# Zero-fill of the padding rows and bias row at start-up: which engine does it, and its semaphores

A Trainium2 kernel in raw Bass, reviewed for correctness before it was run.

## The reference

~~~python
import numpy as np
import jax
import jax.numpy as jnp
def _softmax(x, axis=-1):
    return jax.nn.softmax(x, axis=axis)
def _gelu(x):
    return jax.nn.gelu(x, approximate=True)
def _silu(x):
    return jax.nn.silu(x)
def _sigmoid(x):
    return jax.nn.sigmoid(x)
def _layernorm(x, axis=-1, eps=1e-05):
    m = jnp.mean(x, axis=axis, keepdims=True)
    v = jnp.var(x, axis=axis, keepdims=True)
    return (x - m) / jnp.sqrt(v + eps)
def _scatter_add(tgt, idx, src, axis=0):
    return tgt.at[idx].add(src)
def _segment_sum(src, seg, n):
    return jax.ops.segment_sum(src, seg, n)
kernel_name = 'mk_seq_preln_d1_jaxref_r8_5135a7'
def setup_inputs(seed: int=0):
    np.random.seed(seed)
    _w = jnp.asarray
    def _L0_attn_setup():
        import math
        import jax, jax.numpy as jnp
        import numpy as np
        B, L, D_MODEL = (2, 256, 128)
        N_HEAD, HEAD_DIM = (16, 64)
        ATT_SCALE = 1.0
        key = jax.random.key(seed)
        ks = jax.random.split(key, 6)
        HD = N_HEAD * HEAD_DIM
        def xavier(k, fan_in, fan_out):
            lim = math.sqrt(6.0 / (fan_in + fan_out))
            return jax.random.uniform(k, (fan_in, fan_out), jnp.float32, -lim, lim)
        return {'x': jax.random.normal(ks[0], (B, L, D_MODEL), jnp.float32), 'Wq': xavier(ks[1], D_MODEL, HD), 'bq': jnp.zeros((HD,), jnp.float32), 'Wk': xavier(ks[2], D_MODEL, HD), 'bk': jnp.zeros((HD,), jnp.float32), 'Wv': xavier(ks[3], D_MODEL, HD), 'bv': jnp.zeros((HD,), jnp.float32), 'Wo': xavier(ks[4], HD, D_MODEL), 'bo': jax.random.uniform(ks[5], (D_MODEL,), jnp.float32, -1.0 / math.sqrt(HD), 1.0 / math.sqrt(HD))}
    _L0_attn_in = _L0_attn_setup()
    def _L0_ffn_setup():
        import jax, jax.numpy as jnp
        import numpy as np
        BLOCK = 16
        _GRID = jnp.array([0.0, 0.5, 1.0, 1.5, 2.0, 3.0, 4.0, 6.0], dtype=jnp.float32)
        _MID = jnp.array([0.25, 0.75, 1.25, 1.75, 2.5, 3.5, 5.0], dtype=jnp.float32)
        def fp4_quant_dequant(x):
            shape = x.shape
            xb = x.reshape(shape[:-1] + (shape[-1] // BLOCK, BLOCK))
            scale = jnp.max(jnp.abs(xb), axis=-1, keepdims=True) / 6.0
            scale = jnp.maximum(scale, jnp.float32(1e-12))
            xn = xb / scale
            idx = jnp.searchsorted(_MID, jnp.abs(xn))
            q = _GRID[idx] * jnp.sign(xn) * scale
            return q.reshape(shape)
        def fp4_linear(x, w):
            xq = fp4_quant_dequant(x)
            wq = fp4_quant_dequant(w)
            return jnp.einsum('bsk,nk->bsn', xq, wq)
        key = jax.random.key(seed)
        k1, k2, k3, k4 = jax.random.split(key, 4)
        H, I = (128, 352)
        x = jax.random.normal(k1, (4, 512, H), dtype=jnp.float32)
        w_gate = jax.random.normal(k2, (I, H), dtype=jnp.float32) * 0.02
        w_up = jax.random.normal(k3, (I, H), dtype=jnp.float32) * 0.02
        w_down = jax.random.normal(k4, (H, I), dtype=jnp.float32) * 0.02
        return {'x': x, 'w_gate': w_gate, 'w_up': w_up, 'w_down': w_down}
    _L0_ffn_in = _L0_ffn_setup()
    _d = {'L0_attn_x': _L0_attn_in['x'], 'L0_attn_Wq': _L0_attn_in['Wq'], 'L0_attn_bq': _L0_attn_in['bq'], 'L0_attn_Wk': _L0_attn_in['Wk'], 'L0_attn_bk': _L0_attn_in['bk'], 'L0_attn_Wv': _L0_attn_in['Wv'], 'L0_attn_bv': _L0_attn_in['bv'], 'L0_attn_Wo': _L0_attn_in['Wo'], 'L0_attn_bo': _L0_attn_in['bo'], 'L0_ffn_w_gate': _L0_ffn_in['w_gate'], 'L0_ffn_w_up': _L0_ffn_in['w_up'], 'L0_ffn_w_down': _L0_ffn_in['w_down']}
    _x0 = _d['L0_attn_x']
    _d['L0_attn_x'] = jax.random.normal(jax.random.fold_in(jax.random.key(seed), 1), (32, 256, 128), dtype=_x0.dtype)
    del _x0
    return _d
def reference(L0_attn_x, L0_attn_Wq, L0_attn_bq, L0_attn_Wk, L0_attn_bk, L0_attn_Wv, L0_attn_bv, L0_attn_Wo, L0_attn_bo, L0_ffn_w_gate, L0_ffn_w_up, L0_ffn_w_down):
    def _L0_attn_ref(x, Wq, bq, Wk, bk, Wv, bv, Wo, bo):
        import math
        import jax, jax.numpy as jnp
        import numpy as np
        B, L, D_MODEL = (2, 256, 128)
        N_HEAD, HEAD_DIM = (16, 64)
        ATT_SCALE = 1.0
        b, l, _ = x.shape
        q = (x @ Wq + bq).reshape(b, l, N_HEAD, HEAD_DIM)
        k = (x @ Wk + bk).reshape(b, l, N_HEAD, HEAD_DIM)
        v = (x @ Wv + bv).reshape(b, l, N_HEAD, HEAD_DIM)
        scale = 1.0 / math.sqrt(HEAD_DIM ** ATT_SCALE)
        scores = jnp.einsum('blhd,bmhd->bhlm', q, k) * scale
        attn = jnp.einsum('bhlm,bmhd->blhd', scores, v)
        out = attn.reshape(b, l, N_HEAD * HEAD_DIM) @ Wo + bo
        return out
    def _L0_ffn_ref(x, w_gate, w_up, w_down):
        import jax, jax.numpy as jnp
        import numpy as np
        BLOCK = 16
        _GRID = jnp.array([0.0, 0.5, 1.0, 1.5, 2.0, 3.0, 4.0, 6.0], dtype=jnp.float32)
        _MID = jnp.array([0.25, 0.75, 1.25, 1.75, 2.5, 3.5, 5.0], dtype=jnp.float32)
        def fp4_quant_dequant(x):
            shape = x.shape
            xb = x.reshape(shape[:-1] + (shape[-1] // BLOCK, BLOCK))
            scale = jnp.max(jnp.abs(xb), axis=-1, keepdims=True) / 6.0
            scale = jnp.maximum(scale, jnp.float32(1e-12))
            xn = xb / scale
            idx = jnp.searchsorted(_MID, jnp.abs(xn))
            q = _GRID[idx] * jnp.sign(xn) * scale
            return q.reshape(shape)
        def fp4_linear(x, w):
            xq = fp4_quant_dequant(x)
            wq = fp4_quant_dequant(w)
            return jnp.einsum('bsk,nk->bsn', xq, wq)
        gate = fp4_linear(x, w_gate)
        y = fp4_linear(x, w_up)
        h = jax.nn.silu(gate) * y
        return fp4_linear(h, w_down)
    x = L0_attn_x
    x = x + _L0_attn_ref(_layernorm(x, axis=-1), L0_attn_Wq, L0_attn_bq, L0_attn_Wk, L0_attn_bk, L0_attn_Wv, L0_attn_bv, L0_attn_Wo, L0_attn_bo)
    x = x + _L0_ffn_ref(_layernorm(x, axis=-1), L0_ffn_w_gate, L0_ffn_w_up, L0_ffn_w_down)
    return x
_drawn_inputs = setup_inputs
def setup_inputs(seed=0):
    import zlib
    import numpy as np
    out = dict(_drawn_inputs(seed))
    spreads = {'L0_attn_bq': (0.0, 0.1), 'L0_attn_bk': (0.0, 0.1), 'L0_attn_bv': (0.0, 0.1)}
    factors = {'L0_attn_bo': 8.0, 'L0_ffn_w_gate': 8.0, 'L0_ffn_w_up': 8.0, 'L0_ffn_w_down': 8.0}
    for name, (base, spread) in spreads.items():
        noise = np.random.default_rng([zlib.crc32(name.encode()), seed]).standard_normal(out[name].shape)
        drawn = base * np.exp(spread * noise) if base else spread * noise
        out[name] = jnp.asarray(drawn.astype(out[name].dtype))
    for name, factor in factors.items():
        out[name] = (out[name] * factor).astype(out[name].dtype)
    return out
~~~

## The kernel before

This version failed with a data race:

~~~text
RaceCondition: Serialization hazard (Pool instruction with Q7 core 6 writing SBUF partitions 96-111 then Pool instruction with Q7 core 0 writing SBUF partitions 96-111): the earlier instruction is Pool instruction #6 and engine Pool is only synchronized with Pool instructions through #4 when the current instruction issues; two Q7 cores both reading, or both writing, the same 16 SBUF partitions at the same time can corrupt data and hang the Pool engine (seen on trn2 hardware). Make the Pool engine wait for the earlier instruction's completion before it issues the current one.
Earlier instruction:
I-99 :  PL Memset out=[dt.float32@bo_row_set:[[128, 128], [1, 128]]] mode=Const constant=0  update:S[zeroed]++1
Current instruction:
I-100 :  PL Memset out=[dt.float32@ffn_in_set+107776:[[1120, 32], [1, 128]]] mode=Const constant=0  update:S[zeroed]++1
~~~

~~~python
from contextlib import ExitStack
import numpy as np
import concourse.bass as bass
from concourse import mybir
P = 128
EPS = 1e-5
BLOCK = 16
MAXQ = 6.0
FLOOR = 1e-12
TIES_DOWN = 1.0 - 2.0**-22
C0 = float(341 * 2**14)
C2_ROOT = float(np.sqrt(2.0**22 / 6.0))
HEAD_DIM = 64
ALU = mybir.AluOpType
ACT = mybir.ActivationFunctionType
F32 = mybir.dt.float32
F32R = mybir.dt.float32r
BF16 = mybir.dt.bfloat16
AX_X = mybir.AxisListType.X
def preln_block(nc, x, Wq, bq, Wk, bk, Wv, bv, Wo, bo, w_gate, w_up, w_down, out):
    NB, L, D = x.shape
    HD = Wq.shape[1]
    F = w_gate.shape[0]
    T = L // P
    NP = HD // P
    H = HD // HEAD_DIM
    NC = H // 4
    assert D == P and T == 2 and F <= 3 * P and F % BLOCK == 0 and NB % 2 == 0
    XW = T * D
    HW = T * F
    TAIL = F - P
    GT = (F + P - 1) // P
    LAST = F - (GT - 1) * P
    DOWN = 2 * GT * P
    WN = DOWN + F
    HEADS = [8 * g + 2 * k + r for g in range(H // 8) for r in range(2) for k in range(4)]
    SCALE = float(HEAD_DIM) ** -0.5
    x_v = x.rearrange("b (p t) d -> p b (t d)", t=T)
    out_v = out.rearrange("b (p t) d -> b p (t d)", t=T)
    with ExitStack() as ctx:
        def sb(name, shape, dt=F32):
            return ctx.enter_context(nc.sbuf_tensor(name, shape, dt))
        def ps(name):
            return ctx.enter_context(nc.psum_tensor(name, [P, 512], F32))
        def sem(name):
            return ctx.enter_context(nc.semaphore(name))
        ident = sb("ident", [P, P])
        wqkv_in = [sb(f"w{n}_in", [P, HD]) for n in "qkv"]
        wo_in = sb("wo_in", [P, NP, D])
        bias_in = sb("bias_in", [3 * NP, P])
        bias_T = sb("bias_T", [P, 3 * NP])
        wT = [sb(f"w{n}_T", [P, NP, P]) for n in "qkv"]
        wTc = [sb(f"w{n}_Tc", [P, NP, P]) for n in "qkv"]
        A_T = sb("A_T", [P, H, P])
        B_hi = sb("B_hi", [P, H * D], F32R)
        B_lo = sb("B_lo", [P, H * D], F32R)
        bo_row = sb("bo_row", [P, D])
        ffn_in = sb("ffn_in", [P, WN])
        ffn_y = sb("ffn_y", [P, WN])
        ffn_sq = sb("ffn_sq", [P, WN], BF16)
        ffn_u = sb("ffn_u", [P, WN])
        ffn_q = sb("ffn_q", [P, WN])
        ffn_tail = sb("ffn_tail", [P, P])
        ffn_sc = sb("ffn_sc", [P, 4, WN // BLOCK])
        wg_T = sb("wg_T", [P, F])
        wu_T = sb("wu_T", [P, F])
        wd_T = sb("wd_T", [P, 3, D])
        x_all = sb("x_all", [P, NB, XW])
        half = sb("half", [P, T])
        eps = sb("eps", [P, T])
        stat1 = sb("stat1", [P, T, 6])
        mv1 = sb("mv1", [P, T, 2])
        var1 = sb("var1", [P, T])
        rstd1 = sb("rstd1", [P, T])
        xa = [sb(f"xa{s}", [P, T, D]) for s in range(2)]
        xa_T = sb("xa_T", [P, XW])
        xa_T2 = sb("xa_T2", [P, XW])
        xa_Ts = [xa_T, xa_T2]
        G_hi = sb("G_hi", [P, D], F32R)
        G_lo = sb("G_lo", [P, D], F32R)
        GB = sb("GB", [P, NC, 512])
        M_sb = sb("M_sb", [P, D])
        x1 = [sb(f"x1_{s}", [P, XW]) for s in range(2)]
        stat2 = sb("stat2", [P, T, 6])
        mv2 = sb("mv2", [P, T, 2])
        var2 = sb("var2", [P, T])
        rstd2 = sb("rstd2", [P, T])
        xn = sb("xn", [P, XW])
        xsc = sb("xsc", [P, 4, XW // BLOCK])
        xy = sb("xy", [P, XW])
        xsq = sb("xsq", [P, XW], BF16)
        xu = sb("xu", [P, XW])
        xq = sb("xq", [P, XW])
        xz = sb("xz", [P, XW])
        xz_T = sb("xz_T", [P, XW])
        silu = sb("silu", [P, T, F])
        h = sb("h", [P, HW])
        hsc = sb("hsc", [P, 4, HW // BLOCK])
        hy = sb("hy", [P, HW])
        hsq = sb("hsq", [P, HW], BF16)
        hu = sb("hu", [P, HW])
        hq = sb("hq", [P, HW])
        hz = sb("hz", [P, HW])
        hz_T = sb("hz_T", [P, T, 3 * P])
        out_sb = [sb(f"out{s}", [P, XW]) for s in range(2)]
        ps_gb = [ps("ps_gb0"), ps("ps_gb1")]
        ps_x = ps("ps_x")
        ps_m = ps("ps_m")
        ps_gate = ps("ps_gate")
        ps_up = ps("ps_up")
        ps_h = [ps("ps_h0"), ps("ps_h1")]
        X_T, GRAM = slice(0, XW), slice(XW, XW + D)
        M_, O_ = slice(0, D), slice(D, D + XW)
        s_wattn, s_wffn, s_misc = sem("w_attn_in"), sem("w_ffn_in"), sem("bias_in_s")
        s_x0, s_xrest, s_bo = sem("x_first_in"), sem("x_rest_in"), sem("bo_in")
        s_zero, s_eye0, s_eye = sem("zeroed"), sem("eye_zeroed"), sem("eye_ready")
        s_wtp, s_wts, s_wtc, s_bT = sem("wT_psum"), sem("wT_copied"), sem("wT_centred"), sem("bias_T_s")
        s_abp, s_as, s_bhi, s_blo = sem("AB_psum"), sem("A_copied"), sem("B_hi_copied"), sem("B_lo_copied")
        s_fq, s_fsq, s_fz, s_ftp, s_fts = (sem("ffn_quant_step"), sem("ffn_sq_ready"), sem("ffn_z_ready"),
                                           sem("ffn_T_psum"), sem("ffn_T_copied"))
        s_ones = sem("ones_set")
        s_st1, s_mv1, s_var1, s_rs1, s_xa = (sem("stat1_ready"), sem("mv1_ready"), sem("var1_ready"),
                                             sem("rstd1_ready"), sem("xa_ready"))
        s_gram, s_ghi, s_glo, s_xaT = sem("gram_psum"), sem("G_hi_ready"), sem("G_lo_ready"), sem("xa_T_ready")
        s_gbp, s_gbs, s_mp, s_ms = sem("GB_psum"), sem("GB_ready"), sem("M_psum"), sem("M_ready")
        s_o, s_x1 = sem("O_psum"), sem("x1_ready")
        s_st2, s_mv2, s_var2, s_rs2, s_xn = (sem("stat2_ready"), sem("mv2_ready"), sem("var2_ready"),
                                             sem("rstd2_ready"), sem("xn_ready"))
        s_xq, s_xy, s_xsq, s_xz = sem("x_quant_step"), sem("xy_ready"), sem("xsq_ready"), sem("xz_ready")
        s_zTp, s_zT = sem("xz_T_psum"), sem("xz_T_ready")
        s_gu, s_silu, s_h = sem("gate_up_psum"), sem("silu_ready"), sem("h_ready")
        s_hq, s_hy, s_hsq, s_hz = sem("h_quant_step"), sem("hy_ready"), sem("hsq_ready"), sem("hz_ready")
        s_hTp, s_hT, s_dn = sem("hz_T_psum"), sem("hz_T_ready"), sem("down_psum")
        s_out, s_stored = sem("out_ready"), [sem("out0_stored"), sem("out1_stored")]
        def after(eng, s, n, per=1, k=None):
            if isinstance(n, int) and n < 0:
                return
            eng.wait_ge(s, n * per + (per if k is None else k))
        def have(n):
            return not isinstance(n, int) or 0 <= n < NB
        def blocks(ap):
            return ap.rearrange("p (n b) -> p n b", b=BLOCK)
        def per_block(ap, width):
            return ap.unsqueeze(2).to_broadcast([P, width // BLOCK, BLOCK])
        def pipeline(eng, body):
            body(0, 0)
            body(1, 1)
            with eng.Fori(2, NB - 2, 2) as i:
                body(i, 0)
                body(i + 1, 1)
            for i in range(NB - 2, NB + 2):
                body(i, i % 2)
        block = ctx.enter_context(nc.Block())
        @block.sync
        def _(sp):
            sp.dma_start(x_all[:, 0:2, :], x_v[:, 0:2, :]).then_inc(s_x0, 16)
            for w, W in zip(wqkv_in, (Wq, Wk, Wv)):
                sp.dma_start(w[:, :], W).then_inc(s_wattn, 16)
            sp.dma_start(wo_in[:, :, :], Wo.rearrange("(c p) n -> p c n", p=P)).then_inc(s_wattn, 16)
            for n, b in enumerate((bq, bk, bv)):
                sp.dma_start(bias_in[n * NP:(n + 1) * NP, :], b.rearrange("(c p) -> c p", p=P)).then_inc(s_misc, 16)
            sp.dma_start(x_all[:, 2:NB, :], x_v[:, 2:NB, :]).then_inc(s_xrest, 16)
            sp.wait_ge(s_zero, 1)
            sp.dma_start(bo_row[P - 1:P, :], bo.rearrange("(a d) -> a d", a=1)).then_inc(s_bo, 16)
            def step(i, s):
                b = i - 2
                if have(b):
                    after(sp, s_out, b)
                    sp.dma_start(out_v[b], out_sb[s][:, :]).then_inc(s_stored[s], 16)
            pipeline(sp, step)
            for s in range(2):
                sp.wait_ge(s_stored[s], 16 * NB // 2)
        @block.gpsimd
        def _(pool):
            nc.gpsimd.memset(ident[:, :], 0.0).then_inc(s_eye0, 1)
            nc.gpsimd.memset(bo_row[:, :], 0.0).then_inc(s_zero, 1)
            nc.gpsimd.memset(ffn_in[LAST:P, (GT - 1) * P:GT * P], 0.0).then_inc(s_zero, 1)
            nc.gpsimd.memset(ffn_in[LAST:P, (2 * GT - 1) * P:2 * GT * P], 0.0).then_inc(s_zero, 1)
            nc.gpsimd.memset(ffn_tail[:, 0:P - LAST], 0.0).then_inc(s_zero, 1)
            nc.gpsimd.memset(half[:, :], -0.5).then_inc(s_zero, 1)
            nc.gpsimd.memset(eps[:, :], EPS).then_inc(s_zero, 1)
            for s in range(2):
                nc.gpsimd.memset(xa[s][:, :, D - 1:D], 1.0).then_inc(s_ones, 1)
            pool.wait_ge(s_eye0, 1)
            nc.gpsimd.affine_select(out=ident[:, :], in_=ident[:, :], compare_op=ALU.not_equal, fill=1.0, base=0,
                                    pattern=[[-1, P]], channel_multiplier=1).then_inc(s_eye, 1)
            pool.wait_ge(s_zero, 6)
            def rstd(b, mv, var, rs, s_mv, s_var, s_rs):
                after(pool, s_mv, b, T)
                nc.gpsimd.tensor_tensor(var[:, :], mv[:, :, 1], eps[:, :], ALU.add).then_inc(s_var, 1)
                after(pool, s_var, b)
                nc.gpsimd.tensor_tensor(rs[:, :], var[:, :], half[:, :], ALU.pow).then_inc(s_rs, 1)
            rstd(0, mv1, var1, rstd1, s_mv1, s_var1, s_rs1)
            def step(i, s):
                if have(i - 1):
                    rstd(i - 1, mv2, var2, rstd2, s_mv2, s_var2, s_rs2)
                if have(i + 1):
                    rstd(i + 1, mv1, var1, rstd1, s_mv1, s_var1, s_rs1)
            pipeline(pool, step)
        @block.scalar
        def _(act):
            for n, W in enumerate((w_gate, w_up)):
                full = (GT - 1) * P
                act.dma_start(ffn_in[:, n * GT * P:n * GT * P + full].rearrange("p (c k) -> p c k", k=P),
                              W[0:full, :].rearrange("(c p) k -> p c k", p=P)).then_inc(s_wffn, 16)
                act.dma_start(ffn_in[0:LAST, n * GT * P + full:(n + 1) * GT * P], W[full:F, :]).then_inc(s_wffn, 16)
            act.dma_start(ffn_in[:, DOWN:WN], w_down).then_inc(s_wffn, 16)
            for n in range(3):
                for c in range(2):
                    act.wait_ge(s_wtp, 2 * n + c + 1)
                    nc.scalar.copy(wT[n][:, 4 * c:4 * c + 4, :].rearrange("p a b -> p (a b)"),
                                   ps_gb[c][:, :]).then_inc(s_wts, 1)
            act.wait_ge(s_wtp, 7)
            nc.scalar.copy(bias_T[:, :], ps_x[:, 0:3 * NP]).then_inc(s_bT, 1)
            act.wait_ge(s_fq, 4)
            nc.scalar.activation(ffn_sq[:, :], ffn_y[:, :], ACT.Square, scale=C2_ROOT).then_inc(s_fsq, 1)
            for g in range(NC):
                act.wait_ge(s_abp, g + 1)
                nc.scalar.activation(A_T[:, 4 * g:4 * g + 4, :].rearrange("p a b -> p (a b)"),
                                     [ps_gate, ps_up][g % 2][:, :], ACT.Copy, scale=SCALE).then_inc(s_as, 1)
            for g in range(NC):
                act.wait_ge(s_abp, NC + g + 1)
                nc.scalar.copy(B_hi[:, 512 * g:512 * g + 512], ps_h[g % 2][:, :]).then_inc(s_bhi, 1)
            act.wait_ge(s_ftp, 1)
            nc.scalar.copy(wg_T[:, :], ps_gate[:, 0:F]).then_inc(s_fts, 1)
            act.wait_ge(s_ftp, 2)
            nc.scalar.copy(wu_T[:, :], ps_up[:, 0:F]).then_inc(s_fts, 1)
            act.wait_ge(s_ftp, 3)
            nc.scalar.copy(wd_T[:, :, :].rearrange("p a b -> p (a b)"), ps_m[:, 0:3 * P]).then_inc(s_fts, 1)
            def gb_copy(i, c):
                after(act, s_gbp, i, NC, c + 1)
                nc.scalar.copy(GB[:, c, :], ps_gb[c % 2][:, :]).then_inc(s_gbs, 1)
            def step(i, s):
                if have(i):
                    after(act, s_gram, i)
                    nc.scalar.copy(G_hi[:, :], ps_x[:, GRAM]).then_inc(s_ghi, 1)
                    nc.scalar.copy(xa_Ts[s][:, :], ps_x[:, X_T]).then_inc(s_xaT, 1)
                    gb_copy(i, 0)
                    gb_copy(i, 1)
                if have(i - 2):
                    after(act, s_hy, i - 2)
                    nc.scalar.activation(hsq[:, :], hy[:, :], ACT.Square, scale=C2_ROOT).then_inc(s_hsq, 1)
                if have(i):
                    gb_copy(i, 2)
                    gb_copy(i, 3)
                if have(i - 1):
                    after(act, s_xy, i - 1)
                    nc.scalar.activation(xsq[:, :], xy[:, :], ACT.Square, scale=C2_ROOT).then_inc(s_xsq, 1)
                if have(i - 2):
                    for t in range(T):
                        after(act, s_hTp, i - 2, T, t + 1)
                        nc.scalar.copy(hz_T[:, t, :], ps_h[t][:, 0:3 * P]).then_inc(s_hT, 1)
                if have(i - 1):
                    after(act, s_zTp, i - 1)
                    nc.scalar.copy(xz_T[:, :], ps_x[:, X_T]).then_inc(s_zT, 1)
                    for t in range(T):
                        after(act, s_gu, i - 1, 2 * T, 2 * t + 1)
                        after(act, s_h, i - 2, T)
                        nc.scalar.activation(silu[:, t, :], ps_gate[:, 0:F], ACT.Silu).then_inc(s_silu, 1)
            pipeline(act, step)
        @block.vector
        def _(dve):
            def ln_stats(b, src, stat, s_st, s_rs):
                after(dve, s_rs, b - 1)
                for t in range(T):
                    nc.vector.bn_stats(stat[:, t, :], src[:, t * D:(t + 1) * D]).then_inc(s_st, 1)
            def ln_aggr(stat, mv, s_mv):
                for t in range(T):
                    nc.vector.bn_aggr(mv[:, t, :], stat[:, t, :]).then_inc(s_mv, 1)
            def x_of(b):
                return x_all[:, b, :] if isinstance(b, int) else x_all[:, bass.ds(b, 1), :].rearrange("p a w -> p (a w)")
            def ln1_stats(b):
                ln_stats(b, x_of(b), stat1, s_st1, s_rs1)
            def ln1_apply(b, s):
                after(dve, s_rs1, b)
                after(dve, s_gram, b - 2)
                for t in range(T):
                    nc.vector.tensor_scalar(xa[s][:, t, 0:D - 1], x_of(b)[:, t * D:(t + 1) * D - 1], mv1[:, t, 0:1],
                                            rstd1[:, t:t + 1], ALU.subtract, ALU.mult).then_inc(s_xa, 1)
            def q_max(sc, src, s_q):
                nc.vector.tensor_reduce(sc[:, 0, :], blocks(src), AX_X, ALU.max,
                                        apply_absolute_value=True).then_inc(s_q, 1)
            def q_scale(sc, s_q, b):
                after(dve, s_q, b, 5, 1)
                nc.vector.tensor_scalar(sc[:, 1, :], sc[:, 0, :], 1.0 / MAXQ, FLOOR, ALU.mult, ALU.max).then_inc(s_q, 1)
            def q_recip(sc, s_q, b):
                after(dve, s_q, b, 5, 2)
                nc.vector.reciprocal(sc[:, 2, :], sc[:, 1, :]).then_inc(s_q, 1)
            def q_div(sc, src, y, width, s_q, s_y, b):
                after(dve, s_q, b, 5, 3)
                nc.vector.scalar_tensor_tensor(out=blocks(y), in0=blocks(src), scalar=TIES_DOWN,
                                               in1=per_block(sc[:, 2, :], width), op0=ALU.mult,
                                               op1=ALU.mult).then_inc(s_y, 1)
            def q_u(sq, y, u, s_q, b):
                nc.vector.scalar_tensor_tensor(out=u, in0=sq, scalar=C0, in1=y, op0=ALU.add,
                                               op1=ALU.subtract).then_inc(s_q, 1)
            def q_q(sq, u, q, s_q, b):
                after(dve, s_q, b, 5, 4)
                nc.vector.scalar_tensor_tensor(out=q, in0=sq, scalar=C0, in1=u, op0=ALU.add,
                                               op1=ALU.subtract).then_inc(s_q, 1)
            def q_z(sc, q, z, width, s_q, s_z, b):
                after(dve, s_q, b, 5, 5)
                nc.vector.tensor_tensor(blocks(z), blocks(q), per_block(sc[:, 1, :], width), ALU.mult).then_inc(s_z, 1)
            dve.wait_ge(s_x0, 16)
            ln1_stats(0)
            after(dve, s_st1, 0, T)
            ln_aggr(stat1, mv1, s_mv1)
            dve.wait_ge(s_ones, 2)
            ln1_apply(0, 0)
            dve.wait_ge(s_zero, 6)
            dve.wait_ge(s_wffn, 80)
            q_max(ffn_sc, ffn_in[:, :], s_fq)
            q_scale(ffn_sc, s_fq, 0)
            q_recip(ffn_sc, s_fq, 0)
            dve.wait_ge(s_fq, 3)
            nc.vector.scalar_tensor_tensor(out=blocks(ffn_y[:, :]), in0=blocks(ffn_in[:, :]), scalar=TIES_DOWN,
                                           in1=per_block(ffn_sc[:, 2, :], WN), op0=ALU.mult,
                                           op1=ALU.mult).then_inc(s_fq, 1)
            dve.wait_ge(s_fsq, 1)
            nc.vector.scalar_tensor_tensor(out=ffn_u[:, :], in0=ffn_sq[:, :], scalar=C0, in1=ffn_y[:, :], op0=ALU.add,
                                           op1=ALU.subtract).then_inc(s_fq, 1)
            dve.wait_ge(s_fq, 5)
            nc.vector.scalar_tensor_tensor(out=ffn_q[:, :], in0=ffn_sq[:, :], scalar=C0, in1=ffn_u[:, :], op0=ALU.add,
                                           op1=ALU.subtract).then_inc(s_fq, 1)
            dve.wait_ge(s_fq, 6)
            nc.vector.tensor_tensor(blocks(ffn_y[:, :]), blocks(ffn_q[:, :]), per_block(ffn_sc[:, 1, :], WN),
                                    ALU.mult).then_inc(s_fz, 1)
            dve.wait_ge(s_fz, 1)
            nc.vector.tensor_copy(ffn_tail[:, P - LAST:P], ffn_y[:, DOWN + (GT - 1) * P:WN]).then_inc(s_fz, 1)
            dve.wait_ge(s_bT, 1)
            for n in range(3):
                dve.wait_ge(s_wts, 2 * n + 2)
                nc.vector.tensor_tensor(wTc[n][:, :, 0:P - 1], wT[n][:, :, 0:P - 1],
                                        wT[n][:, :, P - 1:P].to_broadcast([P, NP, P - 1]),
                                        ALU.subtract).then_inc(s_wtc, 1)
                nc.vector.tensor_copy(wTc[n][:, :, P - 1:P],
                                      bias_T[:, n * NP:(n + 1) * NP].unsqueeze(2)).then_inc(s_wtc, 1)
            for g in range(NC):
                dve.wait_ge(s_bhi, g + 1)
                nc.vector.tensor_tensor(B_lo[:, 512 * g:512 * g + 512], ps_h[g % 2][:, :],
                                        B_hi[:, 512 * g:512 * g + 512].bitcast(F32), ALU.subtract).then_inc(s_blo, 1)
            dve.wait_ge(s_bo, 16)
            dve.wait_ge(s_xrest, 16)
            def step(i, s):
                X, HB = i - 1, i - 2
                x1x, x1h = x1[1 - s], x1[s]
                if have(i):
                    after(dve, s_ghi, i)
                    nc.vector.tensor_tensor(G_lo[:, :], ps_x[:, GRAM], G_hi[:, :].bitcast(F32),
                                            ALU.subtract).then_inc(s_glo, 1)
                if have(HB):
                    after(dve, s_h, HB, T)
                    q_max(hsc, h[:, :], s_hq)
                if have(X):
                    after(dve, s_o, X)
                    nc.vector.tensor_tensor(x1x[:, :], ps_m[:, O_], x_of(X), ALU.add).then_inc(s_x1, 1)
                if have(HB):
                    q_scale(hsc, s_hq, HB)
                if have(X):
                    after(dve, s_x1, X)
                    ln_stats(X, x1x, stat2, s_st2, s_rs2)
                    after(dve, s_st2, X, T)
                if have(HB):
                    q_recip(hsc, s_hq, HB)
                if have(X):
                    ln_aggr(stat2, mv2, s_mv2)
                if have(HB):
                    q_div(hsc, h[:, :], hy[:, :], HW, s_hq, s_hy, HB)
                if have(X):
                    after(dve, s_rs2, X)
                    for t in range(T):
                        nc.vector.tensor_scalar(xn[:, t * D:(t + 1) * D], x1x[:, t * D:(t + 1) * D], mv2[:, t, 0:1],
                                                rstd2[:, t:t + 1], ALU.subtract, ALU.mult).then_inc(s_xn, 1)
                    after(dve, s_xn, X, T)
                    q_max(xsc, xn[:, :], s_xq)
                if have(HB):
                    after(dve, s_hsq, HB)
                    q_u(hsq[:, :], hy[:, :], hu[:, :], s_hq, HB)
                if have(X):
                    q_scale(xsc, s_xq, X)
                    q_recip(xsc, s_xq, X)
                if have(HB):
                    q_q(hsq[:, :], hu[:, :], hq[:, :], s_hq, HB)
                if have(X):
                    q_div(xsc, xn[:, :], xy[:, :], XW, s_xq, s_xy, X)
                if have(HB):
                    q_z(hsc, hq[:, :], hz[:, :], HW, s_hq, s_hz, HB)
                if have(X):
                    after(dve, s_xsq, X)
                    q_u(xsq[:, :], xy[:, :], xu[:, :], s_xq, X)
                if have(i + 1):
                    ln1_stats(i + 1)
                    after(dve, s_st1, i + 1, T)
                if have(X):
                    q_q(xsq[:, :], xu[:, :], xq[:, :], s_xq, X)
                if have(i + 1):
                    ln_aggr(stat1, mv1, s_mv1)
                if have(X):
                    q_z(xsc, xq[:, :], xz[:, :], XW, s_xq, s_xz, X)
                if have(i + 1):
                    ln1_apply(i + 1, 1 - s)
                for t in range(T):
                    if have(X):
                        after(dve, s_silu, X, T, t + 1)
                        after(dve, s_gu, X, 2 * T, 2 * t + 2)
                        nc.vector.tensor_tensor(h[:, t * F:(t + 1) * F], ps_up[:, 0:F], silu[:, t, :],
                                                ALU.mult).then_inc(s_h, 1)
                    if t == 0 and have(HB):
                        after(dve, s_dn, HB)
                        if not isinstance(i, int) or i >= 4:
                            dve.wait_ge(s_stored[s], (i - 2 - s) * 8)
                        nc.vector.tensor_tensor(out_sb[s][:, :], ps_h[0][:, 0:XW], x1h[:, :], ALU.add).then_inc(s_out, 1)
                    if t == 0 and have(i):
                        after(dve, s_mp, i)
                        nc.vector.tensor_tensor(M_sb[:, :], ps_m[:, M_], bo_row[:, :], ALU.add).then_inc(s_ms, 1)
            pipeline(dve, step)
        @block.tensor
        def _(pe):
            pe.wait_ge(s_eye, 1)
            pe.wait_ge(s_wattn, 64)
            for n in range(3):
                for c in range(2):
                    if n:
                        pe.wait_ge(s_wts, 2 * (n - 1) + c + 1)
                    for k in range(4):
                        j = 4 * c + k
                        last = nc.tensor.transpose(ps_gb[c][:, k * P:(k + 1) * P], wqkv_in[n][:, j * P:(j + 1) * P],
                                                   ident[:, :])
                    last.then_inc(s_wtp, 1)
            pe.wait_ge(s_misc, 48)
            nc.tensor.transpose(ps_x[:, 0:3 * NP], bias_in[:, :], ident[0:3 * NP, 0:3 * NP]).then_inc(s_wtp, 1)
            pe.wait_ge(s_wtc, 6)
            for g in range(NC):
                if g >= 2:
                    pe.wait_ge(s_as, g - 1)
                for k in range(4):
                    hd = HEADS[4 * g + k]
                    r = slice(HEAD_DIM * (hd % 2), HEAD_DIM * (hd % 2) + HEAD_DIM)
                    last = nc.tensor.matmul([ps_gate, ps_up][g % 2][:, k * P:(k + 1) * P], wTc[1][r, hd // 2, :],
                                            wTc[0][r, hd // 2, :], start=True, stop=True)
                last.then_inc(s_abp, 1)
            for g in range(NC):
                if g >= 2:
                    pe.wait_ge(s_blo, g - 1)
                for k in range(4):
                    hd = HEADS[4 * g + k]
                    r = slice(HEAD_DIM * (hd % 2), HEAD_DIM * (hd % 2) + HEAD_DIM)
                    last = nc.tensor.matmul(ps_h[g % 2][:, k * P:(k + 1) * P], wTc[2][r, hd // 2, :],
                                            wo_in[r, hd // 2, :], start=True, stop=True)
                last.then_inc(s_abp, 1)
            pe.wait_ge(s_fz, 2)
            pe.wait_ge(s_as, NC)
            for n, bank in enumerate((ps_gate, ps_up)):
                for k in range(GT):
                    at = (n * GT + k) * P
                    last = nc.tensor.transpose(bank[:, k * P:(k + 1) * P], ffn_y[:, at:at + P], ident[:, :])
                last.then_inc(s_ftp, 1)
            for k in range(3):
                src = ffn_y[:, DOWN + k * P:DOWN + (k + 1) * P] if k < 2 else ffn_tail[:, :]
                last = nc.tensor.transpose(ps_m[:, k * P:(k + 1) * P], src, ident[:, :])
            last.then_inc(s_ftp, 1)
            pe.wait_ge(s_fts, 3)
            pe.wait_ge(s_blo, NC)
            pe.wait_ge(s_bT, 1)
            def gram(i, s):
                after(pe, s_xa, i, T)
                after(pe, s_zT, i - 2)
                for t in range(T):
                    nc.tensor.transpose(ps_x[:, t * P:(t + 1) * P], xa[s][:, t, :], ident[:, :])
                for t in range(T):
                    last = nc.tensor.matmul(ps_x[:, GRAM], xa[s][:, t, :], xa[s][:, t, :], start=(t == 0),
                                            stop=(t == T - 1))
                last.then_inc(s_gram, 1)
            def attn_out(b, s):
                after(pe, s_ms, b)
                for t in range(T):
                    last = nc.tensor.matmul(ps_m[:, D + t * D:D + (t + 1) * D], xa_Ts[s][:, t * P:(t + 1) * P],
                                            M_sb[:, :], start=True, stop=True)
                last.then_inc(s_o, 1)
            def gb(i, c):
                if c == 0:
                    after(pe, s_ghi, i)
                if c < 2:
                    after(pe, s_gbs, i - 1, NC, c + 3)
                else:
                    after(pe, s_gbs, i, NC, c - 1)
                cols = slice(512 * c, 512 * c + 512)
                nc.tensor.matmul(ps_gb[c % 2][:, :], G_hi[:, :], B_hi[:, cols], start=True, stop=False)
                nc.tensor.matmul(ps_gb[c % 2][:, :], G_hi[:, :], B_lo[:, cols], start=False, stop=False)
                if c == 0:
                    after(pe, s_glo, i)
                nc.tensor.matmul(ps_gb[c % 2][:, :], G_lo[:, :], B_hi[:, cols], start=False,
                                 stop=True).then_inc(s_gbp, 1)
            def m_sum(i, c):
                if c == 0:
                    after(pe, s_x1, i - 1)
                after(pe, s_gbs, i, NC, c + 1)
                for k in range(4):
                    first, last = c == 0 and k == 0, c == NC - 1 and k == 3
                    mm = nc.tensor.matmul(ps_m[:, M_], A_T[:, 4 * c + k, :], GB[:, c, k * D:(k + 1) * D], start=first,
                                          stop=last)
                if last:
                    mm.then_inc(s_mp, 1)
            def gate_up(b, t):
                if t == 0:
                    after(pe, s_zT, b)
                    after(pe, s_h, b - 1, T)
                else:
                    after(pe, s_h, b, T, t)
                z = xz_T[:, t * P:(t + 1) * P]
                nc.tensor.matmul(ps_gate[:, 0:F], z, wg_T[:, :], start=True, stop=True).then_inc(s_gu, 1)
                nc.tensor.matmul(ps_up[:, 0:F], z, wu_T[:, :], start=True, stop=True).then_inc(s_gu, 1)
            def h_transposes(b):
                after(pe, s_hz, b)
                after(pe, s_out, b - 1)
                for t in range(T):
                    for k, at in enumerate((0, P, F - P)):
                        last = nc.tensor.transpose(ps_h[t][:, k * P:(k + 1) * P], hz[:, t * F + at:t * F + at + P],
                                                   ident[:, :])
                    last.then_inc(s_hTp, 1)
            def down(b):
                after(pe, s_hT, b, T)
                for t in range(T):
                    for k in range(3):
                        last = nc.tensor.matmul(ps_h[0][:, t * D:(t + 1) * D], hz_T[:, t, k * P:(k + 1) * P],
                                                wd_T[:, k, :], start=(k == 0), stop=(k == 2))
                last.then_inc(s_dn, 1)
            def step(i, s):
                X, HB = i - 1, i - 2
                if have(i):
                    gram(i, s)
                if have(X):
                    attn_out(X, 1 - s)
                if have(i):
                    gb(i, 0)
                    gb(i, 1)
                    m_sum(i, 0)
                    gb(i, 2)
                    m_sum(i, 1)
                    gb(i, 3)
                    m_sum(i, 2)
                if have(HB):
                    h_transposes(HB)
                if have(i):
                    m_sum(i, 3)
                if have(X):
                    after(pe, s_xz, X)
                    if have(i):
                        after(pe, s_glo, i)
                        after(pe, s_xaT, i)
                    for t in range(T):
                        last = nc.tensor.transpose(ps_x[:, t * P:(t + 1) * P], xz[:, t * P:(t + 1) * P], ident[:, :])
                    last.then_inc(s_zTp, 1)
                    gate_up(X, 0)
                if have(HB):
                    down(HB)
                if have(X):
                    gate_up(X, 1)
            pipeline(pe, step)
_INS = ["L0_attn_x", "L0_attn_Wq", "L0_attn_bq", "L0_attn_Wk", "L0_attn_bk", "L0_attn_Wv", "L0_attn_bv", "L0_attn_Wo",
        "L0_attn_bo", "L0_ffn_w_gate", "L0_ffn_w_up", "L0_ffn_w_down"]
def kernel(**inputs):
    import concourse.bacc as bacc
    from concourse.bass_utils import run_bass_kernel_spmd
    nc = bacc.Bacc("TRN2", target_bir_lowering=False, num_devices=1)
    arrays, args = {}, []
    for name in _INS:
        a = np.ascontiguousarray(inputs[name])
        arrays[f"in_{name}_dram"] = a
        args.append(nc.dram_tensor(f"in_{name}_dram", a.shape, mybir.dt.from_np(a.dtype), kind="ExternalInput").ap())
    shape = inputs["L0_attn_x"].shape
    args.append(nc.dram_tensor("out_0_dram", shape, F32, kind="ExternalOutput").ap())
    preln_block(nc, *args)
    r = run_bass_kernel_spmd(nc, [arrays], core_ids=[0])
    return r.results[0]["out_0_dram"]
~~~

## The change

The two zero-fills of `ffn_in` rows 96 to 127 move from Pool to the Vector engine. Every Pool instruction then starts at partition 0, and each Q7 core stays on its own sixteen partitions. The Vector engine counts its two fills on a new semaphore and waits for them before the weight quantisation reads `ffn_in`. The `bo_row` fill gets its own semaphore for the bias DMA, and the shared Pool count drops from six to three.

~~~diff
--- before.py
+++ after.py
@@ -117,9 +117,9 @@
         s_wtp, s_wts, s_wtc, s_bT = sem("wT_psum"), sem("wT_copied"), sem("wT_centred"), sem("bias_T_s")
         s_abp, s_as, s_bhi, s_blo = sem("AB_psum"), sem("A_copied"), sem("B_hi_copied"), sem("B_lo_copied")
         s_fq, s_fsq, s_fz, s_ftp, s_fts = (sem("ffn_quant_step"), sem("ffn_sq_ready"), sem("ffn_z_ready"),
                                            sem("ffn_T_psum"), sem("ffn_T_copied"))
-        s_ones = sem("ones_set")
+        s_ones, s_bo0, s_pad = sem("ones_set"), sem("bo_zeroed"), sem("ffn_rows_zeroed")
         s_st1, s_mv1, s_var1, s_rs1, s_xa = (sem("stat1_ready"), sem("mv1_ready"), sem("var1_ready"),
                                              sem("rstd1_ready"), sem("xa_ready"))
         s_gram, s_ghi, s_glo, s_xaT = sem("gram_psum"), sem("G_hi_ready"), sem("G_lo_ready"), sem("xa_T_ready")
         s_gbp, s_gbs, s_mp, s_ms = sem("GB_psum"), sem("GB_ready"), sem("M_psum"), sem("M_ready")
@@ -159,9 +159,9 @@
             sp.dma_start(wo_in[:, :, :], Wo.rearrange("(c p) n -> p c n", p=P)).then_inc(s_wattn, 16)
             for n, b in enumerate((bq, bk, bv)):
                 sp.dma_start(bias_in[n * NP:(n + 1) * NP, :], b.rearrange("(c p) -> c p", p=P)).then_inc(s_misc, 16)
             sp.dma_start(x_all[:, 2:NB, :], x_v[:, 2:NB, :]).then_inc(s_xrest, 16)
-            sp.wait_ge(s_zero, 1)
+            sp.wait_ge(s_bo0, 1)
             sp.dma_start(bo_row[P - 1:P, :], bo.rearrange("(a d) -> a d", a=1)).then_inc(s_bo, 16)
             def step(i, s):
                 b = i - 2
                 if have(b):
@@ -172,20 +172,18 @@
                 sp.wait_ge(s_stored[s], 16 * NB // 2)
         @block.gpsimd
         def _(pool):
             nc.gpsimd.memset(ident[:, :], 0.0).then_inc(s_eye0, 1)
-            nc.gpsimd.memset(bo_row[:, :], 0.0).then_inc(s_zero, 1)
-            nc.gpsimd.memset(ffn_in[LAST:P, (GT - 1) * P:GT * P], 0.0).then_inc(s_zero, 1)
-            nc.gpsimd.memset(ffn_in[LAST:P, (2 * GT - 1) * P:2 * GT * P], 0.0).then_inc(s_zero, 1)
+            nc.gpsimd.memset(bo_row[:, :], 0.0).then_inc(s_bo0, 1)
             nc.gpsimd.memset(ffn_tail[:, 0:P - LAST], 0.0).then_inc(s_zero, 1)
             nc.gpsimd.memset(half[:, :], -0.5).then_inc(s_zero, 1)
             nc.gpsimd.memset(eps[:, :], EPS).then_inc(s_zero, 1)
             for s in range(2):
                 nc.gpsimd.memset(xa[s][:, :, D - 1:D], 1.0).then_inc(s_ones, 1)
             pool.wait_ge(s_eye0, 1)
             nc.gpsimd.affine_select(out=ident[:, :], in_=ident[:, :], compare_op=ALU.not_equal, fill=1.0, base=0,
                                     pattern=[[-1, P]], channel_multiplier=1).then_inc(s_eye, 1)
-            pool.wait_ge(s_zero, 6)
+            pool.wait_ge(s_zero, 3)
             def rstd(b, mv, var, rs, s_mv, s_var, s_rs):
                 after(pool, s_mv, b, T)
                 nc.gpsimd.tensor_tensor(var[:, :], mv[:, :, 1], eps[:, :], ALU.add).then_inc(s_var, 1)
                 after(pool, s_var, b)
@@ -300,16 +298,19 @@
                                                op1=ALU.subtract).then_inc(s_q, 1)
             def q_z(sc, q, z, width, s_q, s_z, b):
                 after(dve, s_q, b, 5, 5)
                 nc.vector.tensor_tensor(blocks(z), blocks(q), per_block(sc[:, 1, :], width), ALU.mult).then_inc(s_z, 1)
+            nc.vector.memset(ffn_in[LAST:P, (GT - 1) * P:GT * P], 0.0).then_inc(s_pad, 1)
+            nc.vector.memset(ffn_in[LAST:P, (2 * GT - 1) * P:2 * GT * P], 0.0).then_inc(s_pad, 1)
             dve.wait_ge(s_x0, 16)
             ln1_stats(0)
             after(dve, s_st1, 0, T)
             ln_aggr(stat1, mv1, s_mv1)
             dve.wait_ge(s_ones, 2)
             ln1_apply(0, 0)
-            dve.wait_ge(s_zero, 6)
+            dve.wait_ge(s_zero, 3)
             dve.wait_ge(s_wffn, 80)
+            dve.wait_ge(s_pad, 2)
             q_max(ffn_sc, ffn_in[:, :], s_fq)
             q_scale(ffn_sc, s_fq, 0)
             q_recip(ffn_sc, s_fq, 0)
             dve.wait_ge(s_fq, 3)
~~~

## The check

The check is the build for the chip, then a run in the instruction-level simulator with its race detector on. The run must end, and the outputs must be finite and agree with the reference within bounds. The ways it can end:

A. it passes
B. a data race: two accesses to the same memory (SBUF, PSUM or DRAM) that nothing orders, a PSUM bank conflict among them
C. a semaphore race: a wait that different increments can meet, or an increment or clear that is not ordered with a wait and can change what the wait sees
D. deadlock or hang: instructions wait on each other for ever, whether the build finds the cycle, the simulator stops, or the run times out
E. NaN or inf turns up in an output or on the way
F. wrong values: finite, but they differ from the reference by more than the check allows
G. a read of memory that was never written or still holds another tile's data, or an access out of bounds
H. the build refuses the kernel: no space, an operand or instruction that the hardware rules do not allow, or a check of the builder such as low-precision accumulation
I. the chip stops the program with an error

## The review, before the run

**Pool core mapping.** F = 352 gives GT = 3 and LAST = 96. The old fills covered partitions 96:128, so core 0 served rows that core 6 had just written for `bo_row`. The remaining Pool operands (`ident`, `bo_row`, `ffn_tail`, `half`, `eps`, `xa[s]`, `mv`, `var`, `rs`) all span 128 partitions from 0. The reported pair is gone and no other Pool instruction has that shape. Pool read-after-write is covered by `s_eye0`, `pool.wait_ge(s_zero, 3)` and `s_var`.

**Counts.**
- `s_zero` gets three increments (tail, half, eps). Both remaining waits, on Pool and Vector, ask for 3.
- `s_bo0` gets one, and SP waits for 1 before it writes row 127 of `bo_row`. Vector waits `s_bo` for 16, so it is ordered after the fill through SP.
- `s_pad` gets two, and Vector waits for 2 before `q_max(ffn_sc, ffn_in[:, :], s_fq)`.

**`ffn_in`.** The fills touch rows 96:128 of columns 256:384 and 640:768. The DMAs write columns 0:256 and 384:640 on all rows, rows 0:96 of the filled columns, and 768:1120. Nothing overlaps. `s_wffn` reaches 80 from five DMAs. Padded rows quantise to 0 with scale 1e-12 and a finite reciprocal, so no NaN arises.

**New Vector fills.** They have no tensor input and start on a quadrant boundary, so no two-quadrant input hazard arises.

**`ffn_tail`.** Pool writes columns 0:32 and Vector writes 32:128. PE reads after `s_fz` 2, which follows Vector's `s_zero` wait.

**Code the earlier run may not have reached.**
- Set-up banks: `s_wts` 2(n-1)+c+1, `s_as` and `s_blo` g-1 and then NC, `s_fts` 3 and `s_bT` cover every reuse. `HEADS` keeps one row half per bank in each A and B group.
- `ps_m`: `m_sum` waits `s_x1`, `attn_out` waits `s_ms`.
- `ps_h`: `h_transposes` waits `s_out`, `down` waits `s_hT`.
- `ps_gate` and `ps_up`: PE waits `s_h`.
- `ps_gb`: PE waits c+3 or c-1 on `s_gbs`.
- `ps_x` writes: `gram(i)` waits `s_zT` for i-2, and the `xz` transposes wait `s_glo` and `s_xaT`. For `gram(1)`, where the `s_zT` wait is skipped, `s_glo` and `s_gbs` from step 0 cover it. At step 32, `gate_up(30, 0)` has already waited `s_zT`.
- SBUF reuse: `hz`, `xz`, `xa`, `GB`, `G_hi`, `x1` and `M_sb` each have a cross-engine chain.
- Stores: `(i - 2 - s) * 8` is 16 per earlier store on that slot, 240 at i = 32 and 33. SP ends on 256.
- Quantiser counts: five `s_q` increments per block match waits 1 to 5.
- Deadlock: one full step with blocks i, i-1 and i-2, plus steps 0 and 30 to 33, gave no cycle.

**Numerics.** With C0 = 341·2^14, the sum crosses 2^23 near y = 2 and 2^24 near y = 4, so the rounding steps are 0.5, 1 and 2 as the FP4 grid needs. The centred weights with a ones column reproduce q, k, v and `bo`. The three-term split keeps G·B accurate.

**Space.** About 175 KB per partition is used, with all eight PSUM banks.

**Least trusted place.** ACT copies `G_hi` from `ps_x[:, GRAM]`, increments `s_ghi`, then copies `xa_Ts[s]` from `ps_x[:, X_T]`. Vector waits only `s_ghi` before it reads `ps_x[:, GRAM]` for `G_lo`. These two reads of one bank by two engines have no order in either direction. The Trainium skill page "PSUM — Partial Sum Buffer" says ScalarE and VectorE reads of one bank and quadrant collide on the chip, even at disjoint columns. No bytes conflict, so the simulated values are right. The outcome turns on whether the detector counts read against read in a bank. The diff does not touch this code, and the rest of the pipeline is carefully ordered, so a pass is the likelier outcome, with this as the main risk.

Chances: A 60%, B 29%, C 2%, D 2%, E 1%, F 3%, G 1%, H 1%, I 1%.

Forecast: A

## The result

The version failed with a data race.

~~~text
PsumBankConflict: PSUM bank conflict (core 0): DVE READ(ps_x) and the earlier Activation READ(ps_x) both use PSUM bank 2, partitions 0-31, and nothing orders them: the earlier instruction is Activation instruction #26 and engine DVE is only synchronized with Activation instructions through #25. Two engines may not access one 2048-byte PSUM bank within the same 32-partition quadrant at the same time, reads included and whether or not their bytes overlap (here partitions 0-127 on Activation and 0-127 on DVE): the bank is one single-ported RAM per partition and the hardware does not arbitrate. On trn2 the NEFF runs to completion and NRT reports TRAINIUM_NC_ERROR_TYPE_PSUM_COLLISION (NRT_EXEC_COMPLETED_WITH_ERR, code 1004), a colliding read can return corrupted data and a colliding Activation or DVE write is mostly dropped; measured for every pairing of a PE write, an Activation read or write and a DVE read or write in one block, clean across quadrants and across banks. Order the two with a semaphore wait, or put them on different banks. (neuron-cc's scheduler fences such pairs, in a pass concourse does not run; Tile serializes the accesses to each PSUM bank.)
Prior Instruction I-236 : ACT TensorCopy out=[dt.float32@xa_T_set:[[256, 128], [1, 256]]] in=[dt.float32@ps_x_set:[[512, 128], [1, 256]]]  update:S[xa_T_ready]++1
Current Instruction I-500 : DVE TensorTensor wait:S[G_hi_ready]>=1 out=[dt.float32r@G_lo_set:[[128, 128], [1, 128]]] in=[dt.float32@ps_x_set+256:[[512, 128], [1, 128]], dt.float32@G_hi_set:[[128, 128], [1, 128]]] op=AluOpType.subtract  update:S[G_lo_ready]++1
~~~

## The repair

A later version passed the same check. Against the failing version:

~~~diff
--- before.py
+++ after.py
@@ -232,8 +232,9 @@
                 if have(i):
                     after(act, s_gram, i)
                     nc.scalar.copy(G_hi[:, :], ps_x[:, GRAM]).then_inc(s_ghi, 1)
+                    gb_copy(i, 0)
+                    after(act, s_glo, i)
                     nc.scalar.copy(xa_Ts[s][:, :], ps_x[:, X_T]).then_inc(s_xaT, 1)
-                    gb_copy(i, 0)
                     gb_copy(i, 1)
                 if have(i - 2):
                     after(act, s_hy, i - 2)
~~~

## Why

The fault is in the pipeline's `step` functions, in lines that the change leaves alone. In `step` on the Scalar engine, two copies read bank `ps_x` one after the other:

`nc.scalar.copy(G_hi[:, :], ps_x[:, GRAM]).then_inc(s_ghi, 1)`
`nc.scalar.copy(xa_Ts[s][:, :], ps_x[:, X_T]).then_inc(s_xaT, 1)`

In its own `step`, the Vector engine runs `after(dve, s_ghi, i)` and then subtracts `G_hi` from `ps_x[:, GRAM]` into `G_lo`. The semaphore `s_ghi` rises when the first copy completes. That same event frees the Vector read, while the second copy needs no further wait. Nothing makes the Vector read wait for `s_xaT`, and nothing makes the second copy wait for `s_glo`. The two reads can therefore run together.

The message matches this for block 0. The Vector wait is `S[G_hi_ready]>=1`, which is `0 * 1 + 1`. Before its first step the Scalar engine issues 5 DMAs, 6 `wT` copies, 1 `bias_T` copy, 1 Square, 4 `A_T` activations, 4 `B_hi` copies and 3 FFN weight copies. That is 24, and on that count the `G_hi` copy is #25 and the `xa_T` copy is #26. The Vector engine is synchronized through #25 and the conflict is with #26.

The columns do not overlap: `X_T` is 0 to 255 and `GRAM` is 256 to 383. That does not help, because the rule goes by bank and 32-partition quadrant, reads included. Both reads use bank 2 and all 128 partitions.

The change under review did not create this. It removed the Pool hazard, and that hazard had hidden this one. The earlier run reported Pool's third memset. The identity's `affine_select` comes later in Pool's order, and the Tensor engine waits for `s_eye` before its first transpose, so step 0 could not yet have run. In the second run step 0 was reached, so Pool had got past its fills with no report.

The repair puts two things before the `xa_Ts` copy: `gb_copy(i, 0)` and `after(act, s_glo, i)`. The new wait removes the fault directly. These three reads of the bank now run in the order `G_hi`, `G_lo`, `xa_Ts`, each released by the one before. This is a real ordering and does not merely silence the check.

No cycle arises. The `G_lo` subtraction needs `s_ghi` for the same block, and the Scalar engine has already raised that before it waits.

Moving `gb_copy(i, 0)` does not have to accompany the wait for correctness. By the code it orders the pair too: the copy waits for `s_gbp`, raised by the third matmul of `gb(i, 0)`, and the Tensor engine issues that matmul only after `after(pe, s_glo, i)`. With the move, the explicit wait is therefore already met when the Scalar engine reaches it. The move does not fill the time until `G_lo` is done, because this copy cannot start before then either; it puts the copy that `m_sum(i, 0)` waits for ahead of the `xa_Ts` copy.

Either half should be enough by itself; neither alone was run. Waiting for `s_xaT` on the Vector engine before the subtraction would also order the pair, at the cost of delaying `G_lo` (not run). The evidence does not show which of these the check needs as a minimum, nor how the choices compare in speed.

## On a chip

It can do harm on a chip when the two reads overlap in time: `PSUM_COLLISION` with status 1004, and colliding reads that can return wrong data. This rests on the skill page "PSUM — Partial Sum Buffer", which reports ScalarE reads against VectorE reads colliding in one bank and quadrant even at disjoint columns, and on the tool's message. This kernel was not run on a chip.

## The review in hindsight

The review found the exact pair and said that the reads "have no order in either direction", then chose A, with B at 29%. It put the right question, "The outcome turns on whether the detector counts read against read in a bank". The step that went wrong is how it settled that question, by "The diff does not touch this code, and the rest of the pipeline is carefully ordered".

Neither reason closes the suspicion. The skill page that the review itself cites counts reads against reads as collisions. Code outside the diff deserved no credit, because the earlier run had stopped at a Pool memset that precedes the identity on which all pipeline steps depend. The review's own heading, "Code the earlier run may not have reached", says as much.

Its checks of the Pool fills, the semaphore counts and `ffn_in` were right, and the Pool report did not come back.

## What to carry to other kernels

For each PSUM bank, list every access by the Tensor, Scalar and Vector engines, reads included, and name the wait that orders each pair from different engines; disjoint columns do not excuse a pair. When one engine reads a bank twice and signals after the first read, a reader on another engine released by that signal races with the second read unless a wait orders the two. When a change removes an early failure, the code behind it may still be untested, so review the later code as if it were new.
